# Graph attention layer: edge convolution, edge scores, segment softmax, node update

A Trainium2 kernel in raw Bass, and a series of changes to it. Each change is traced through the code, then its result is given.

The kernel runs a graph layer as a series of passes: edge convolution with segment maxima, edge scoring, a softmax numerator, segment sums and a final node update. Inside each pass every engine it uses has its own instruction stream, and in all but the softmax and sum passes `in_steps` runs its stages as a software pipeline in which a stage with lag L handles window n-L at step n, in the listed order, with peeled first steps, a `Fori` loop and a tail. Most buffers have two slots chosen by `t` (or `s`); some have as many as the unroll factor `U`, which is 4 in `score_pass` and 6 in `node_pass`. Inside a pass counting semaphores carry all ordering between engines, so a slot may be rewritten only when some wait, direct or earlier on the same engine's stream, covers its last reader on another engine. PSUM banks hold the transposes and products, and gathers and scatters are indirect DMAs from the GpSimd queue.

## The inputs

The reference program's inputs, by name, type and shape:

~~~text
x: float32 [100000, 128]
src: int32 [50000]
dst: int32 [50000]
edge_type_64: int32 [50000]
L0_gnn_W1_in: float32 [256, 128]
L0_gnn_b1_in: float32 [128]
L0_gnn_W2_in: float32 [128, 128]
L0_gnn_b2_in: float32 [128]
L0_gnn_W1_hid: float32 [256, 128]
L0_gnn_b1_hid: float32 [128]
L0_gnn_W2_hid: float32 [128, 128]
L0_gnn_b2_hid: float32 [128]
L0_gnn_W1_out: float32 [256, 128]
L0_gnn_b1_out: float32 [128]
L0_gnn_W2_out: float32 [128, 128]
L0_gnn_b2_out: float32 [128]
L1_gnn_rel_embed_weight: float32 [64, 128]
L1_gnn_W: float32 [128, 128]
~~~

## The kernel

This version passes the check below. Parts that the changes do not touch are left out, as marked.

~~~python
import concourse.bass as bass
from concourse import mybir
from contextlib import ExitStack
F32 = mybir.dt.float32
I32 = mybir.dt.int32
ALU = mybir.AluOpType
ACT = mybir.ActivationFunctionType
AX = mybir.AxisListType
P = 128
TILES = 4
WIN = TILES * P
PIECE = 8
SUM_W = P + 4
SKIP = float(1 << 20)
HUGE = 3.0e38
EPS = 1e-5
RELATIONS = 64
def window(ap, w):
    return ap[bass.ds(w, 1)].rearrange("o p n -> (o p) n")
def hold(eng, go, sem, value):
    if not isinstance(value, int):
        value = eng.to_reg(value)
        eng.wait_ge(go, 1)
    eng.wait_ge(sem, value)
def later(i):
    return not isinstance(i, int) or i > 0
def in_steps(eng, count, unroll, *stages):
    deepest = max(lag for _, lag in stages)
    peeled = 1 + -(-deepest // unroll)
    def step(i, s):
        for stage, lag in stages:
            r, t = i + (s - lag) // unroll, (s - lag) % unroll
            if not isinstance(i, int) or 0 <= r * unroll + t < count:
                stage(r, t)
    for n in range(peeled * unroll):
        step(n // unroll, n % unroll)
    with eng.Fori(peeled, count // unroll) as i:
        for s in range(unroll):
            step(i, s)
    for n in range(count // unroll * unroll, count + deepest):
        step(n // unroll, n % unroll)
def edge_conv_pass(nc, tag, consts, *, first, last, dst_row, table_in, x_rows, table_out, f_in, f_out,
# ... lines 43 to 47 left out
    with ctx:
        ctx.enter_context(nc.cleanup_on_exit())
        banks = consts["banks"]
        def sb(name, shape, dt=F32):
            return ctx.enter_context(nc.sbuf_tensor(f"{tag}_{name}", shape, dt))
        def sem(name):
            return nc.alloc_semaphore(f"{tag}_{name}")
# ... lines 55 to 87 left out
        if first:
            xd_stored = [sem(f"xd_stored{s}") for s in (0, 1)]
            stats_ready, mean_var_ready, std_ready = sem("stats_ready"), sem("mean_var_ready"), sem("std_ready")
            rstd_ready, shift_ready, normed_ready = sem("rstd_ready"), sem("shift_ready"), sem("normed_ready")
        else:
            scan_in_loaded = [sem(f"scan_in_loaded{s}") for s in (0, 1)]
# ... lines 94 to 104 left out
        def at(i, s):
            w = i * 2 + s
            return (windows - 1) - w if backward else w
# ... lines 108 to 114 left out
        def _(sp):
# ... lines 116 to 131 left out
            def store(i, s):
# ... lines 133 to 135 left out
                bulk(sp, n, bulk_done)
            in_steps(sp, windows, 2, (load, 0), (store, 4), *([(load_xd, 2)] if last else []))
            for s in (0, 1):
                sp.wait_ge(segmax_stored[s], 16 * rounds)
# ... lines 140 to 143 left out
        def _(pool):
            def gather(i, s):
                n = i * 2 + s
                hold(pool, go, gather_idx_ready, n + 1)
                if later(i):
                    if first:
                        hold(pool, go, normed_ready, n - 1)
                        hold(pool, go, xd_stored[s], 16 * i)
                    else:
                        hold(pool, go, x_transposed, n - 1)
                for k in range(gathers):
                    pool.indirect_dma_start(
                        rows_in[s][:, k, :], None, (x_rows if first else table_in)[:, :],
                        bass.IndirectOffsetOnAxis(ap=gather_idx[s][:, k:k + 1], axis=0)).then_inc(gathered[s], 16)
            def scatter(i, s):
                n = i * 2 + s
                hold(pool, go, scatter_idx_ready, n + 1)
                hold(pool, go, rows_ready, n + 1)
                for k in range(TILES):
                    pool.indirect_dma_start(
                        table_out[:, :], bass.IndirectOffsetOnAxis(ap=scatter_idx[s][:, k:k + 1], axis=0),
                        rows_out[s][:, k, :], None,
                        bounds_check=table_out.shape[0] - 1, oob_is_err=False).then_inc(scattered[s], 16)
            in_steps(pool, windows, 2, (gather, 0), (scatter, 3))
            for s in (0, 1):
                pool.wait_ge(scattered[s], 16 * TILES * rounds)
        @block.vector
        def _(dve):
            dve.wait_ge(weights_in, 5 * 16)
            nc.vector.tensor_tensor(wd[:, :], w1a[:, :], w1b[:, :], ALU.subtract).then_inc(wd_ready, 1)
            def next_indices(i, s):
                n = i * 2 + s
                if later(i):
# ... lines 177 to 181 left out
                ins.then_inc(gather_idx_ready, 1)
            def moments(i, s):
                n = i * 2 + s
                dve.wait_ge(gathered[s], 16 * gathers * (i + 1))
                for k in range(gathers):
                    ins = nc.vector.bn_stats(stats[s][:, k, :], rows_in[s][:, k, :])
                ins.then_inc(stats_ready, 1)
                hold(dve, go, stats_ready, n + 1)
                for k in range(gathers):
                    ins = nc.vector.bn_aggr(mean_var[s][:, k, :], stats[s][:, k, :])
                ins.then_inc(mean_var_ready, 1)
            def scale_and_shift(i, s):
                n = i * 2 + s
                dve.wait_ge(std_ready, n + 1)
                nc.vector.reciprocal(rstd[s][:, :], std[s][:, :]).then_inc(rstd_ready, 1)
                dve.wait_ge(rstd_ready, n + 1)
                nc.vector.scalar_tensor_tensor(shift[s][:, :], mean_var[s][:, :, 0], -1.0, rstd[s][:, :],
                                               ALU.mult, ALU.mult).then_inc(shift_ready, 1)
            def masks(i, s):
                n = i * 2 + s
                dve.wait_ge(drow_in[s], 16 * (i + 1))
                beside = drow[s][:, 2:] if backward else drow[s][:, :WIN]
                nc.vector.tensor_tensor(keep[s][:, :], drow[s][:, 1:WIN + 1], beside, ALU.is_equal).then_inc(keep_ready, 1)
                if last:
                    dve.wait_ge(keep_ready, n + 1)
                    nc.vector.tensor_scalar(penalty[s][:, :], keep[s][:, :], -1.0, HUGE, ALU.add, ALU.mult).then_inc(penalty_ready, 1)
            def spread(i, s):
                n = i * 2 + s
                dve.wait_ge(scan_in_loaded[s], 16 * (i + 1))
# ... lines 211 to 245 left out
            if first:
                in_steps(dve, windows, 2, (moments, 2), (maxima, 4), (scale_and_shift, 2), (rows, 4), (masks, 2),
                         (next_indices, 0))
            else:
                in_steps(dve, windows, 2, (maxima, 4), (rows, 4), (masks, 2), (spread, 2), (next_indices, 0))
        @block.scalar
        def _(act):
            act.wait_ge(weights_in, 5 * 16)
            def roots(i, s):
                n = i * 2 + s
                act.wait_ge(mean_var_ready, n + 1)
                nc.scalar.activation(std[s][:, :], mean_var[s][:, :, 1], ACT.Sqrt, bias=eps_col[:, :]).then_inc(std_ready, 1)
                act.dma_start(window(xd_stream, at(i, s)),
                              rows_in[s][:, TILES:, :].rearrange("p k f -> p (k f)")).then_inc(xd_stored[s], 16)
            def normalise(i, s):
                n = i * 2 + s
                act.wait_ge(shift_ready, n + 1)
                if later(i):
                    act.wait_ge(x_transposed, n - 1)
                for k in range(gathers):
                    ins = nc.scalar.activation(normed[s][:, k, :], rows_in[s][:, k, :], ACT.Relu,
                                               bias=shift[s][:, k:k + 1], scale=rstd[s][:, k:k + 1])
                ins.then_inc(normed_ready, 1)
            def move_x(i, s):
                n = i * 2 + s
# ... lines 271 to 289 left out
            if first:
                in_steps(act, windows, 2, (roots, 0), (layer2, 2), (layer1, 1), (normalise, 0), (move_x, 0))
            else:
                in_steps(act, windows, 2, (layer2, 2), (layer1, 1), (move_x, 0))
        @block.tensor
        def _(pe):
            def turn_x(i, s):
                n = i * 2 + s
                if first:
                    pe.wait_ge(normed_ready, n + 1)
                else:
                    pe.wait_ge(gathered[s], 16 * gathers * (i + 1))
# ... lines 302 to 317 left out
            def layer2(i, s):
# ... lines 319 to 322 left out
                nc.tensor.matmul(ps_value[:, :], w2[:, :], hidden[s][:, :], start=True, stop=True).then_inc(value_summed, 1)
            def turn_maxima(i, s):
                n = i * 2 + s
                pe.wait_ge(segmax_ready, n + 1)
# ... lines 327 to 332 left out
            pe.wait_ge(wd_ready, 1)
            in_steps(pe, windows, 2, (layer2, 2), (layer1, 1), (turn_maxima, 2), (turn_x, 0))
def score_pass(nc, consts, *, dst_row, type_row, x1_table, f_in, xd_stream, et_stream, rel, scores, windows):
    ctx = ExitStack()
    with ctx:
        ctx.enter_context(nc.cleanup_on_exit())
        banks = consts["banks"]
        def sb(name, shape, dt=F32):
            return ctx.enter_context(nc.sbuf_tensor(f"sc_{name}", shape, dt))
        def sem(name):
            return nc.alloc_semaphore(f"sc_{name}")
        SIDES = 2 * TILES
# ... lines 345 to 355 left out
        U = 4
# ... lines 357 to 376 left out
        gather_idx_ready = sem("gather_idx_ready")
        normed_ready, arg_summed, tanh_ready = sem("normed_ready"), sem("arg_summed"), sem("tanh_ready")
        product_ready, score_ready = sem("product_ready"), sem("score_ready")
        def at(i, s):
            return (windows - 1) - (i * U + s)
        def names(i, s):
            return i * U + s, s % 2, i * (U // 2) + s // 2, later(i) or s > 1
# ... lines 384 to 386 left out
        def _(sp):
            sp.dma_start(rel_sb[:, :], rel).then_inc(rel_in, 16)
            def load_destinations(i, s):
                n, t, before, reused = names(i, s)
                if reused:
                    hold(sp, go, keep_ready, n - 1)
                sp.dma_start(drow[t][:, :], window(dst_row, at(i, s)).to_broadcast([P, WIN + 2])).then_inc(drow_in[t], 16)
            def load_maxima(i, s):
                n, t, before, reused = names(i, s)
                if reused:
                    hold(sp, go, full_ready, n - 1)
                sp.dma_start(scan_in[t][:, :], window(f_in, at(i, s))).then_inc(scan_in_loaded[t], 16)
            def load_xd(i, s):
                n, t, before, reused = names(i, s)
                if reused:
                    hold(sp, go, xt_ready, n - 1)
                sp.dma_start(xd[t][:, :], window(xd_stream, at(i, s))).then_inc(xd_in[t], 16)
            def load_relations(i, s):
                n, t, before, reused = names(i, s)
                if reused:
                    hold(sp, go, onehot_ready, n - 1)
                sp.dma_start(trow[t][:, :], window(type_row, at(i, s)).to_broadcast([RELATIONS, WIN])).then_inc(trow_in[t], 16)
            def store(i, s):
                n, t, before, reused = names(i, s)
                hold(sp, go, normed_ready, n + 1)
                sp.dma_start(window(et_stream, at(i, s)),
                             normed[t][:, TILES:, :].rearrange("p k f -> p (k f)")).then_inc(et_stored[t], 16)
            in_steps(sp, windows, U, (load_destinations, 0), (load_maxima, 1), (load_xd, 2), (load_relations, 2), (store, 6))
            for t in (0, 1):
                sp.wait_ge(et_stored[t], 16 * (windows // 2))
        @block.gpsimd
        def _(pool):
            def gather(i, s):
                n, t, before, reused = names(i, s)
                hold(pool, go, gather_idx_ready, n + 1)
                if later(i):
                    hold(pool, go, normed_ready, n - (U - 1))
                for k in range(TILES):
                    pool.indirect_dma_start(
                        sides[s][:, k, :], None, x1_table[:, :],
                        bass.IndirectOffsetOnAxis(ap=gather_idx[t][:, k:k + 1], axis=0)).then_inc(gathered[t], 16)
            def roots(i, s):
                n, t, before, reused = names(i, s)
                hold(pool, go, var_ready, n + 1)
                nc.gpsimd.tensor_tensor(rstd[t][:, :], var_eps[t][:, :], consts["minus_half"][:, :], ALU.pow).then_inc(rstd_ready, 1)
            in_steps(pool, windows, U, (gather, 0), (roots, 2))
        @block.vector
        def _(dve):
            def next_indices(i, s):
                n, t, before, reused = names(i, s)
                if reused:
                    hold(dve, go, gathered[t], 16 * TILES * before)
                nc.vector.tensor_copy(gather_idx[t][:, :], consts["src_all"][:, bass.ds(at(i, s) * TILES, TILES)]).then_inc(gather_idx_ready, 1)
            def masks(i, s):
                n, t, before, reused = names(i, s)
                dve.wait_ge(drow_in[t], 16 * (before + 1))
                if reused:
                    dve.wait_ge(penalty_ready, n - 1)
                nc.vector.tensor_tensor(keep[t][:, :], drow[t][:, 1:WIN + 1], drow[t][:, 2:], ALU.is_equal).then_inc(keep_ready, 1)
            def relations(i, s):
                n, t, before, reused = names(i, s)
                dve.wait_ge(trow_in[t], 16 * (before + 1))
                if reused:
                    dve.wait_ge(arg_summed, n - 1)
                nc.vector.tensor_scalar(onehot[t][:, :], trow[t][:, :], relation_col[:, :], None, ALU.is_equal).then_inc(onehot_ready, 1)
            def spread(i, s):
                n, t, before, reused = names(i, s)
                dve.wait_ge(scan_in_loaded[t], 16 * (before + 1))
                dve.wait_ge(penalty_ready, n + 1)
                if reused:
                    dve.wait_ge(full_transposed, n - 1)
                if later(i) or s:
                    dve.wait_ge(full_ready, n)
                nc.vector.tensor_tensor_scan(full[t][:, ::-1], penalty[t][:, ::-1], scan_in[t][:, ::-1],
                                             full[1 - t][:, 0:1] if later(i) or s else 0.0,
                                             ALU.add, ALU.max).then_inc(full_ready, 1)
            def moments(i, s):
                n, t, before, reused = names(i, s)
                dve.wait_ge(full_transposed, n + 1)
                dve.wait_ge(xd_in[t], 16 * (before + 1))
                if later(i):
                    dve.wait_ge(normed_ready, n - (U - 1))
                nc.vector.tensor_tensor(sides[s][:, TILES:, :].rearrange("p k f -> p (k f)"), ps_full[t][:, :], xd[t][:, :],
                                        ALU.add).then_inc(xt_ready, 1)
                dve.wait_ge(gathered[t], 16 * TILES * (before + 1))
                for k in range(TILES):
                    nc.vector.bn_stats(stats[t][:, k, :], sides[s][:, k, :])
                dve.wait_ge(xt_ready, n + 1)
                for k in range(TILES, SIDES):
                    ins = nc.vector.bn_stats(stats[t][:, k, :], sides[s][:, k, :])
                ins.then_inc(stats_ready, 1)
                hold(dve, go, stats_ready, n + 1)
                for k in range(SIDES):
                    ins = nc.vector.bn_aggr(mean_var[t][:, k, :], stats[t][:, k, :])
                ins.then_inc(mean_var_ready, 1)
                dve.wait_ge(mean_var_ready, n + 1)
                if reused:
                    dve.wait_ge(rstd_ready, n - 1)
                nc.vector.tensor_scalar(var_eps[t][:, :], mean_var[t][:, :, 1], EPS, None, ALU.add).then_inc(var_ready, 1)
            def shifts(i, s):
                n, t, before, reused = names(i, s)
                dve.wait_ge(rstd_ready, n + 1)
                if reused:
                    dve.wait_ge(normed_ready, n - 1)
                nc.vector.scalar_tensor_tensor(shift[t][:, :], mean_var[t][:, :, 0], -1.0, rstd[t][:, :],
                                               ALU.mult, ALU.mult).then_inc(shift_ready, 1)
            def score(i, s):
                n, t, before, reused = names(i, s)
                dve.wait_ge(tanh_ready, n + 1)
                nc.vector.tensor_tensor(product[t][:, :, :].rearrange("p k f -> p (k f)"), tanh_sb[t][:, :],
                                        normed[t][:, TILES:, :].rearrange("p k f -> p (k f)"), ALU.mult).then_inc(product_ready, 1)
                hold(dve, go, product_ready, n + 1)
                nc.vector.tensor_reduce(scores[:, bass.ds(at(i, s) * TILES, TILES)], product[t][:, :, :], AX.X, ALU.add).then_inc(score_ready, 1)
            in_steps(dve, windows, U, (shifts, 5), (moments, 4), (masks, 2), (relations, 4), (spread, 3), (score, 6), (next_indices, 1))
        @block.scalar
        def _(act):
            def penalties(i, s):
                n, t, before, reused = names(i, s)
                act.wait_ge(keep_ready, n + 1)
                if reused:
                    act.wait_ge(full_ready, n - 1)
                nc.scalar.activation(penalty[t][:, :], keep[t][:, :], ACT.Identity, bias=consts["minus_huge"][:, :],
                                     scale=HUGE).then_inc(penalty_ready, 1)
            def normalise(i, s):
                n, t, before, reused = names(i, s)
                act.wait_ge(shift_ready, n + 1)
                if reused:
                    act.wait_ge(arg_summed, n - 1)
                    act.wait_ge(product_ready, n - 1)
                    act.wait_ge(et_stored[t], 16 * before)
                for k in range(SIDES):
                    ins = nc.scalar.activation(normed[t][:, k, :], sides[s][:, k, :], ACT.Relu,
                                               bias=shift[t][:, k:k + 1], scale=rstd[t][:, k:k + 1])
                ins.then_inc(normed_ready, 1)
            def tanhs(i, s):
                n, t, before, reused = names(i, s)
                act.wait_ge(arg_summed, n + 1)
                if reused:
                    act.wait_ge(product_ready, n - 1)
                nc.scalar.activation(tanh_sb[t][:, :], ps_arg[t][:, :], ACT.Tanh).then_inc(tanh_ready, 1)
            in_steps(act, windows, U, (tanhs, 4), (normalise, 3), (penalties, 0))
        @block.tensor
        def _(pe):
            def turn_maxima(i, s):
                n, t, before, reused = names(i, s)
                pe.wait_ge(full_ready, n + 1)
                if reused:
                    pe.wait_ge(xt_ready, n - 1)
                for k in range(TILES):
                    ins = nc.tensor.transpose(ps_full[t][:, k * P:(k + 1) * P], full[t][:, k * P:(k + 1) * P], ident[:, :])
                ins.then_inc(full_transposed, 1)
            def argument(i, s):
                n, t, before, reused = names(i, s)
                pe.wait_ge(normed_ready, n + 1)
                pe.wait_ge(onehot_ready, n + 1)
                if reused:
                    pe.wait_ge(tanh_ready, n - 1)
                nc.tensor.matmul(ps_arg[t][:, :], ident[:, :], normed[t][:, :TILES, :].rearrange("p k f -> p (k f)"),
                                 start=True, stop=False)
                for k in range(TILES):
                    ins = nc.tensor.matmul(ps_arg[t][:, k * P:(k + 1) * P], onehot[t][:, k * P:(k + 1) * P], rel_sb[:, :],
                                           start=False, stop=k == TILES - 1)
                ins.then_inc(arg_summed, 1)
            pe.wait_ge(rel_in, 16)
            in_steps(pe, windows, U, (argument, 2), (turn_maxima, 0))
def softmax_pass(nc, consts, *, scores, weights, edges_padded_from):
    ctx = ExitStack()
    with ctx:
        ctx.enter_context(nc.cleanup_on_exit())
        n = scores.shape[1]
        dst_sb = consts["dst_seg_all"]
        pad = ctx.enter_context(nc.sbuf_tensor("sm_pad", [P, n], F32))
        masked = ctx.enter_context(nc.sbuf_tensor("sm_masked", [P, n], F32))
        largest = ctx.enter_context(nc.sbuf_tensor("sm_largest", [P, 1], F32))
        largest_one = ctx.enter_context(nc.sbuf_tensor("sm_largest_one", [1, 1], F32))
        as_row, on_all = consts["banks"][0][0:1, :P], consts["banks"][1][:, 0:1]
        minus_largest = ctx.enter_context(nc.sbuf_tensor("sm_minus_largest", [P, 1], F32))
        masked_ready = nc.alloc_semaphore("sm_masked_ready")
        largest_ready = nc.alloc_semaphore("sm_largest_ready")
        row_ready = nc.alloc_semaphore("sm_row_ready")
        all_ready = nc.alloc_semaphore("sm_all_ready")
        minus_ready = nc.alloc_semaphore("sm_minus_ready")
        weights_ready = nc.alloc_semaphore("sm_weights_ready")
        go = consts["go"]
        block = ctx.enter_context(nc.Block())
        @block.vector
        def _(dve):
            nc.vector.tensor_scalar(pad[:, :], dst_sb[:, :], float(edges_padded_from), -HUGE, ALU.is_ge, ALU.mult).then_inc(masked_ready, 1)
            dve.wait_ge(masked_ready, 1)
            nc.vector.tensor_tensor(masked[:, :], scores[:, :], pad[:, :], ALU.add).then_inc(masked_ready, 1)
            dve.wait_ge(masked_ready, 2)
            nc.vector.tensor_reduce(largest[:, :], masked[:, :], AX.X, ALU.max).then_inc(largest_ready, 1)
            dve.wait_ge(row_ready, 1)
            nc.vector.tensor_reduce(largest_one[:, :], as_row[:, :], AX.X, ALU.max).then_inc(largest_ready, 1)
            dve.wait_ge(all_ready, 1)
            nc.vector.tensor_scalar(minus_largest[:, :], on_all[:, :], -1.0, None, ALU.mult).then_inc(minus_ready, 1)
        @block.tensor
        def _(pe):
            pe.wait_ge(largest_ready, 1)
            nc.tensor.transpose(as_row[:, :], largest[:, :], consts["ident"][:, :]).then_inc(row_ready, 1)
            pe.wait_ge(largest_ready, 2)
            nc.tensor.matmul(on_all[:, :], consts["ones"][0:1, 0, :P], largest_one[:, :], start=True, stop=True).then_inc(all_ready, 1)
        @block.scalar
        def _(act):
            act.wait_ge(minus_ready, 1)
            nc.scalar.activation(weights[:, :], masked[:, :], ACT.Exp, bias=minus_largest[:, :]).then_inc(weights_ready, 1)
def sum_pass(nc, consts, *, src_row, et_stream, sums_table, weights, windows):
    rounds = windows // 2
    ctx = ExitStack()
    with ctx:
        ctx.enter_context(nc.cleanup_on_exit())
        banks = consts["banks"]
        def sb(name, shape, dt=F32):
            return ctx.enter_context(nc.sbuf_tensor(f"sum_{name}", shape, dt))
        def sem(name):
            return nc.alloc_semaphore(f"sum_{name}")
# ... lines 603 to 627 left out
        def _(sp):
            sp.wait_ge(ones_ready, 2)
            def load(i, s):
                n = i * 2 + s
                if later(i):
                    hold(sp, go, n_later_ready, n - 1)
                sp.dma_start(srow[s][:, :], window(src_row, n).to_broadcast([P, WIN])).then_inc(srow_in[s], 16)
                if later(i):
                    hold(sp, go, weighted_ready, n - 1)
                sp.dma_start(et[s][:, :, :P], window(et_stream, n).rearrange("p (k f) -> p k f", k=TILES)).then_inc(et_in[s], 16)
            load(0, 0)
            load(0, 1)
            with sp.Fori(1, rounds) as i:
                load(i, 0)
                load(i, 1)
# ... lines 643 to 682 left out
        def _(pe):
            def sums(i, s):
                n = i * 2 + s
                pe.wait_ge(equal_ready, n + 1)
                pe.wait_ge(weighted_ready, n + 1)
                if later(i):
                    pe.wait_ge(summed_ready, n - 1)
                for a in range(TILES):
                    for b in range(TILES):
                        ins = nc.tensor.matmul(ps_sum[s][a // 2][:, a % 2, :], equal[s][:, b, a * P:(a + 1) * P],
                                               weighted[s][:, b, :], start=b == 0, stop=b == TILES - 1)
                ins.then_inc(sums_made, 1)
            sums(0, 0)
            sums(0, 1)
            with pe.Fori(1, rounds) as i:
                sums(i, 0)
                sums(i, 1)
        @block.scalar
        def _(act):
            def move_out(i, s):
                n = i * 2 + s
                act.wait_ge(sums_made, n + 1)
                if later(i):
                    act.wait_ge(scattered, 16 * TILES * (n - 1))
                nc.scalar.copy(summed[s][:, 0:2, :], ps_sum[s][0])
                nc.scalar.copy(summed[s][:, 2:4, :], ps_sum[s][1]).then_inc(summed_ready, 1)
            move_out(0, 0)
            move_out(0, 1)
            with act.Fori(1, rounds) as i:
                move_out(i, 0)
                move_out(i, 1)
        @block.gpsimd
        def _(pool):
            def scatter(i, s):
                n = i * 2 + s
                hold(pool, go, idx_ready, n + 1)
                hold(pool, go, summed_ready, n + 1)
                if later(i) or s:
                    hold(pool, go, scattered, 16 * TILES * n)
                for k in range(TILES):
                    pool.indirect_dma_start(
                        sums_table[:, :], bass.IndirectOffsetOnAxis(ap=scatter_idx[s][:, k:k + 1], axis=0),
                        summed[s][:, k, :], None, compute_op=ALU.add).then_inc(scattered, 16)
            scatter(0, 0)
            scatter(0, 1)
            with pool.Fori(1, rounds) as i:
                scatter(i, 0)
                scatter(i, 1)
            pool.wait_ge(scattered, 16 * TILES * windows)
def node_pass(nc, consts, *, x1_table, sums_table, wt, out, nodes):
    rows = P * PIECE
    full_pieces = nodes // rows
    tail = (nodes - full_pieces * rows) // PIECE
    pieces = full_pieces + (1 if tail else 0)
    assert tail * PIECE == nodes - full_pieces * rows
    U = 6
    HALVES = PIECE // TILES
    ctx = ExitStack()
    with ctx:
        ctx.enter_context(nc.cleanup_on_exit())
        banks = consts["banks"]
        def sb(name, shape, slots):
            return [ctx.enter_context(nc.sbuf_tensor(f"n_{name}{s}", shape, F32)) for s in range(slots)]
        def sem(name):
            return nc.alloc_semaphore(f"n_{name}")
# ... lines 748 to 764 left out
        weight_ready, rweight_ready, h_ready = sem("weight_ready"), sem("rweight_ready"), sem("h_ready")
        mean_agg_ready, with_agg_ready = sem("mean_agg_ready"), sem("with_agg_ready")
        turned, transposed_ready, multiplied = sem("turned"), sem("transposed_ready"), sem("multiplied")
        fifth_ready, leaky_ready, result_ready = sem("fifth_ready"), sem("leaky_ready"), sem("result_ready")
# ... lines 769 to 772 left out
        def parts_of(i, s):
            return tail if tail and isinstance(i, int) and i * U + s == full_pieces else P
        def has_before(i, s):
            return later(i) or s > 1
        @block.sync
        def _(sp):
            sp.dma_start(wt_sb[:, :], wt).then_inc(wt_in, 16)
            def load(i, s):
                n, p = i * U + s, parts_of(i, s)
                if later(i):
                    hold(sp, go, result_ready, n - (U - 1))
                sp.dma_start(x1[s][:p, :, :], piece(x1_table, n, p)).then_inc(x1_in[s], 16)
                if later(i):
                    hold(sp, go, mean_agg_ready, n - (U - 1))
                sp.dma_start(sums[s][:p, :, :], piece(sums_table, n, p)).then_inc(sums_in[s], 16)
            def store(i, s):
                n, p = i * U + s, parts_of(i, s)
                hold(sp, go, result_ready, n + 1)
                sp.dma_start(piece(out, n, p), result[s % 2][:p, :, :]).then_inc(stored[s], 16)
            in_steps(sp, pieces, U, (store, 6), (load, 0))
            for s in range(U):
                sp.wait_ge(stored[s], 16 * (-(-(pieces - s) // U)))
        @block.gpsimd
        def _(pool):
            def finish(i, s):
                n, p = i * U + s, parts_of(i, s)
                pool.wait_ge(leaky_ready, n + 1)
                if has_before(i, s):
                    pool.wait_ge(stored[(s - 2) % U], 16 * (i + 1 if s > 1 else i))
                nc.gpsimd.tensor_tensor(result[s % 2][:p, :, :], leaky[s % 2][:p, :, :], x1[s][:p, :, :], ALU.add).then_inc(result_ready, 1)
            def means(i, s):
                n, p, t = i * U + s, parts_of(i, s), s % 2
                pool.wait_ge(rweight_ready, n + 1)
                if has_before(i, s):
                    pool.wait_ge(with_agg_ready, n - 1)
                nc.gpsimd.tensor_tensor(mean_agg[t][:p, :, :], sums[s][:p, :, :P],
                                        rweight[t][:p, :].unsqueeze(2).to_broadcast([p, PIECE, P]), ALU.mult).then_inc(mean_agg_ready, 1)
            in_steps(pool, pieces, U, (means, 0), (finish, 3))
        @block.vector
        def _(dve):
            def moments(i, s):
                n, p, t = i * U + s, parts_of(i, s), s % 2
                dve.wait_ge(x1_in[s], 16 * (i + 1))
                for k in range(PIECE):
                    ins = nc.vector.bn_stats(stats[t][:p, k, :], x1[s][:p, k, :])
                ins.then_inc(stats_ready, 1)
                dve.wait_ge(sums_in[s], 16 * (i + 1))
                nc.vector.tensor_scalar(weight[t][:p, :], sums[s][:p, :, P], 1e-10, None, ALU.add).then_inc(weight_ready, 1)
                hold(dve, go, stats_ready, n + 1)
                for k in range(PIECE):
                    ins = nc.vector.bn_aggr(mean_var[t][:p, k, :], stats[t][:p, k, :])
                ins.then_inc(mean_var_ready, 1)
                dve.wait_ge(weight_ready, n + 1)
                nc.vector.reciprocal(rweight[t][:p, :], weight[t][:p, :]).then_inc(rweight_ready, 1)
            def scale_and_shift(i, s):
                n, p, t = i * U + s, parts_of(i, s), s % 2
                dve.wait_ge(std_ready, n + 1)
                nc.vector.reciprocal(rstd[t][:p, :], std[t][:p, :]).then_inc(rstd_ready, 1)
                dve.wait_ge(rstd_ready, n + 1)
                nc.vector.scalar_tensor_tensor(shift[t][:p, :], mean_var[t][:p, :, 0], -1.0, rstd[t][:p, :],
                                               ALU.mult, ALU.mult).then_inc(shift_ready, 1)
            def attention(i, s):
                n, p, t = i * U + s, parts_of(i, s), s % 2
                dve.wait_ge(h_ready, n + 1)
                dve.wait_ge(mean_agg_ready, n + 1)
                if has_before(i, s):
                    dve.wait_ge(turned, n - 1)
                nc.vector.tensor_tensor(with_agg[t][:p, :, :], mean_agg[t][:p, :, :], h[t][:p, :, :], ALU.add).then_inc(with_agg_ready, 1)
            def leak(i, s):
                n, p, t = i * U + s, parts_of(i, s), s % 2
                dve.wait_ge(fifth_ready, n + 1)
                if has_before(i, s):
                    dve.wait_ge(result_ready, n - 1)
                for b in range(HALVES):
                    ins = nc.vector.tensor_tensor(leaky[t][:p, b * TILES:(b + 1) * TILES, :], ps_o[t][b][:p, :, :],
                                                  fifth[t][:p, b * TILES:(b + 1) * TILES, :], ALU.max)
                ins.then_inc(leaky_ready, 1)
            in_steps(dve, pieces, U, (attention, 2), (moments, 0), (leak, 3), (scale_and_shift, 0))
        @block.scalar
        def _(act):
            def roots(i, s):
                n, p, t = i * U + s, parts_of(i, s), s % 2
                act.wait_ge(mean_var_ready, n + 1)
                nc.scalar.activation(std[t][:p, :], mean_var[t][:p, :, 1], ACT.Sqrt, bias=eps_col[:p, :]).then_inc(std_ready, 1)
            def normalise(i, s):
                n, p, t = i * U + s, parts_of(i, s), s % 2
                act.wait_ge(shift_ready, n + 1)
                if has_before(i, s):
                    act.wait_ge(with_agg_ready, n - 1)
                for k in range(PIECE):
                    ins = nc.scalar.activation(h[t][:p, k, :], x1[s][:p, k, :], ACT.Relu,
                                               bias=shift[t][:p, k:k + 1], scale=rstd[t][:p, k:k + 1])
                ins.then_inc(h_ready, 1)
            def move_turned(i, s):
                n, p, t = i * U + s, parts_of(i, s), s % 2
                act.wait_ge(turned, n + 1)
                if has_before(i, s):
                    act.wait_ge(multiplied, n - 1)
                for b in range(HALVES):
                    ins = nc.scalar.copy(transposed[t][:, b * TILES:(b + 1) * TILES, :p], ps_t[t][b][:, :, :p])
                ins.then_inc(transposed_ready, 1)
            def fifths(i, s):
                n, p, t = i * U + s, parts_of(i, s), s % 2
                act.wait_ge(multiplied, n + 1)
                if has_before(i, s):
                    act.wait_ge(leaky_ready, n - 1)
                for b in range(HALVES):
                    ins = nc.scalar.mul(fifth[t][:p, b * TILES:(b + 1) * TILES, :], ps_o[t][b][:p, :, :], 0.2)
                ins.then_inc(fifth_ready, 1)
            in_steps(act, pieces, U, (roots, 0), (fifths, 3), (move_turned, 2), (normalise, 0))
        @block.tensor
        def _(pe):
            pe.wait_ge(wt_in, 16)
            def turn(i, s):
                n, p, t = i * U + s, parts_of(i, s), s % 2
                pe.wait_ge(with_agg_ready, n + 1)
                if has_before(i, s):
                    pe.wait_ge(transposed_ready, n - 1)
                for k in range(PIECE):
                    ins = nc.tensor.transpose(ps_t[t][k // TILES][:, k % TILES, :p], with_agg[t][:p, k, :], ident[:p, :p])
                ins.then_inc(turned, 1)
            def multiply(i, s):
                n, p, t = i * U + s, parts_of(i, s), s % 2
                pe.wait_ge(transposed_ready, n + 1)
                if has_before(i, s):
                    pe.wait_ge(leaky_ready, n - 1)
                for k in range(PIECE):
                    ins = nc.tensor.matmul(ps_o[t][k // TILES][:p, k % TILES, :], transposed[t][:, k, :p], wt_sb[:, :],
                                           start=True, stop=True)
                ins.then_inc(multiplied, 1)
            in_steps(pe, pieces, U, (multiply, 3), (turn, 2))
def build(nc, x, by_edge, dst_row, src_row, type_row, conv, rel, wt, out):
    nodes = x.shape[0]
    windows = dst_row.shape[0]
    edge_tiles = windows * TILES
    assert windows % 2 == 0
    table_rows = -(-(nodes + 1) // (P * PIECE)) * P * PIECE
    pieces = table_rows // (P * PIECE)
    assert pieces == windows
    node_piece = nodes // windows
    node_tail = nodes - node_piece * windows
    def dram(name, shape):
        return nc.dram_tensor(name, shape, F32, kind="Internal").ap()
# ... lines 916 to 919 left out
    with ctx:
        def sb(name, shape, dt=F32):
            return ctx.enter_context(nc.sbuf_tensor(name, shape, dt))
# ... lines 923 to 936 left out
        go = ctx.enter_context(nc.semaphore("set_up"))
        banks = [ctx.enter_context(nc.psum_tensor(f"bank{b}", [P, WIN], F32)) for b in range(8)]
# ... lines 939 to 945 left out
        with ExitStack() as setup:
            zeros_ready, memset_done = ctx.enter_context(nc.semaphore("zeros_ready")), ctx.enter_context(nc.semaphore("memset_done"))
            iota_done, cleared = ctx.enter_context(nc.semaphore("iota_done")), ctx.enter_context(nc.semaphore("cleared"))
            const_done = ctx.enter_context(nc.semaphore("const_done"))
            by_edge_in, inner_ready = ctx.enter_context(nc.semaphore("by_edge_in")), ctx.enter_context(nc.semaphore("inner_ready"))
            block = setup.enter_context(nc.Block())
            @block.gpsimd
            def _(pool):
                nc.gpsimd.memset(ones[:, :, :], 1.0).then_inc(memset_done, 1)
                nc.gpsimd.iota(spare_i[:, :], [[P, TILES]], base=table_rows, channel_multiplier=1).then_inc(iota_done, 1)
                nc.gpsimd.iota(relation_i[:, :], [[0, 1]], base=0, channel_multiplier=1).then_inc(iota_done, 1)
                pool.wait_ge(memset_done, 1)
                nc.gpsimd.affine_select(ident[:, :], ones[:, 0, :P], [[-1, P]], ALU.is_equal, 0.0, base=0, channel_multiplier=1)
                nc.gpsimd.affine_select(later_mask[:, :, :], ones[:, :, :], [[-P, TILES], [1, WIN]], ALU.is_gt, 0.0,
                                        base=0, channel_multiplier=-1)
            @block.vector
            def _(dve):
                nc.vector.memset(zeros[:, :], 0.0).then_inc(zeros_ready, 1)
                nc.vector.memset(eps_col[:, :], EPS).then_inc(go, 1)
                dve.wait_ge(iota_done, 2)
                nc.vector.tensor_copy(spare_rows[:, :], spare_i[:, :])
                nc.vector.tensor_copy(relation_col[:, :], relation_i[:, :]).then_inc(const_done, 1)
                nc.vector.memset(minus_half[:, :], -0.5)
                nc.vector.memset(minus_huge[:, :], -HUGE)
                dve.wait_ge(by_edge_in, 5 * 16)
                for k, beside in enumerate((next_all, prev_all)):
                    nc.vector.tensor_tensor(inner[k][:, :], dst_seg_all[:, :], beside[:, :], ALU.is_equal).then_inc(inner_ready, 1)
                for k, made in enumerate((ends, firsts)):
                    dve.wait_ge(inner_ready, k + 1)
                    nc.vector.scalar_tensor_tensor(made[:, :], inner[k][:, :], SKIP, dst_seg_all[:, :], ALU.mult, ALU.add)
            @block.sync
            def _(sp):
                for k, t in enumerate((src_all, dst_all, dst_seg_all, next_all, prev_all)):
                    sp.dma_start(t[:, :], by_edge[k]).then_inc(by_edge_in, 16)
                sp.wait_ge(zeros_ready, 1)
                with sp.Fori(0, pieces) as n:
                    clear(sp, table2, n, P, cleared)
                sp.dma_start(x1_table[nodes - node_tail:nodes, :], x[nodes - node_tail:nodes, :]).then_inc(cleared, 16)
                spare = (table_rows - nodes) // PIECE
                sp.dma_start(x1_table[nodes:nodes + spare * PIECE, :].rearrange("(p j) f -> p (j f)", j=PIECE),
                             zeros[:spare, :PIECE * P]).then_inc(cleared, 16)
                sp.dma_start(sums_table[table_rows:, :].rearrange("(p j) f -> p (j f)", j=TILES), zeros[:, :TILES * SUM_W]).then_inc(cleared, 16)
                sp.wait_ge(cleared, 16 * (pieces + 3))
        def copy_x(sp, n, sem):
            size = node_piece * P // 16
# ... lines 991 to 1003 left out
def kernel(x, src, dst, edge_type_64, **p):
# ... lines 1005 to 1034 left out
    ap = {n: nc.dram_tensor(n, a.shape, mybir.dt.from_np(a.dtype), kind="ExternalInput").ap() for n, a in arrays.items()}
    out = nc.dram_tensor("out", x.shape, F32, kind="ExternalOutput").ap()
# ... lines 1037 to 1040 left out
~~~

## The check

Each version is built for the chip and then run in the instruction-level simulator with its race detector on. The run must end, and the outputs must be finite and agree with the reference within bounds. A version can fail by a data race (a PSUM bank conflict among them), a semaphore race, a deadlock, NaN or inf, wrong values, a read of memory that it has not written, or a refusal by the build. The simulator fills memory that was never written with NaN and refuses most reads of bytes that still belong to an earlier tile.

## Change 1, to the kernel above

~~~diff
--- before.py
+++ after.py
@@ -847,7 +847,7 @@
                     ins = nc.vector.tensor_tensor(leaky[t][:p, b * TILES:(b + 1) * TILES, :], ps_o[t][b][:p, :, :],
                                                   fifth[t][:p, b * TILES:(b + 1) * TILES, :], ALU.max)
                 ins.then_inc(leaky_ready, 1)
-            in_steps(dve, pieces, U, (attention, 2), (moments, 0), (leak, 3), (scale_and_shift, 0))
+            in_steps(dve, pieces, U, (scale_and_shift, 1), (moments, 0), (attention, 2), (leak, 4))
         @block.scalar
         def _(act):
             def roots(i, s):
@@ -879,7 +879,7 @@
                 for b in range(HALVES):
                     ins = nc.scalar.mul(fifth[t][:p, b * TILES:(b + 1) * TILES, :], ps_o[t][b][:p, :, :], 0.2)
                 ins.then_inc(fifth_ready, 1)
-            in_steps(act, pieces, U, (roots, 0), (fifths, 3), (move_turned, 2), (normalise, 0))
+            in_steps(act, pieces, U, (normalise, 1), (fifths, 3), (roots, 0), (move_turned, 2))
         @block.tensor
         def _(pe):
             pe.wait_ge(wt_in, 16)
~~~

In `node_pass` the vector engine's stages are reordered, with `scale_and_shift` one step deep and `leak` four, and the scalar engine's are reordered with `normalise` one step deep. Two things are to be checked: whether `means` has finished reading `rweight[t]` before `moments` two pieces later overwrites it, and whether the waits on `std_ready`, `shift_ready` and `leaky_ready` form no cycle in the new order.

The only write of `rweight[t]` is the reciprocal that ends `moments`(n); its reader is `means`(n-2) on GpSimd. `moments` waits on `x1_in`, `sums_in`, `stats_ready` and `weight_ready`. The load behind `sums_in` holds `mean_agg_ready` at `n - (U - 1)`, five back, and for n = 2 not at all.

The covering wait is `dve.wait_ge(mean_agg_ready, n + 1)` in `attention`. Step 2 handles `moments`(2) and `attention`(0), and the list now puts `moments` first. By then the vector engine has passed only `moments`(0) and (1) and `scale_and_shift`(0) and (1), whose `std_ready` goes back to `roots` and `moments`; no GpSimd instruction is in that chain. `moments`(2) can overwrite `rweight[0]` while `means`(0) reads it.

At vector step n, `scale_and_shift`(n-1) needs `roots`(n-1), which follows `normalise`(n-2) and so `scale_and_shift`(n-2), vector step n-1. `leak`(n-4) needs `fifths`(n-4), which needs `leak`(n-6), vector step n-2. Those waits all go back, so no cycle forms; the data race stands.

Verdict: it fails with a data race.

Result: the version failed with a data race.

~~~text
RaceCondition: Single-core race (core 0)
WRITE(n_rweight0) without proper synchronization with prior op READ(n_rweight0) which is Pool instruction #3637, but this WRITE is only synchronized with Pool instructions through #3636.
Prior Instruction I-5971 :  PL TensorTensor wait:S[n_rweight_ready]>=1 out=[dt.float32@n_mean_agg0_set:[[1024, 128], [1, 1024]]] in=[dt.float32@n_sums0_set:[[1056, 128], [132, 8], [1, 128]], dt.float32@n_rweight0_set:[[8, 128], [1, 8], [0, 128]]] op=AluOpType.mult  update:S[n_mean_agg_ready]++1
Current Instruction I-6200 : DVE Reciprocal wait:S[n_weight_ready]>=3 out=[dt.float32@n_rweight0_set:[[8, 128], [1, 8]]] in=[dt.float32@n_weight0_set:[[8, 128], [1, 8]]]  update:S[n_rweight_ready]++1
~~~

## Change 2, to the kernel above

~~~diff
--- before.py
+++ after.py
@@ -428,6 +428,8 @@
             def roots(i, s):
                 n, t, before, reused = names(i, s)
                 hold(pool, go, var_ready, n + 1)
+                if reused:
+                    hold(pool, go, normed_ready, n - 1)
                 nc.gpsimd.tensor_tensor(rstd[t][:, :], var_eps[t][:, :], consts["minus_half"][:, :], ALU.pow).then_inc(rstd_ready, 1)
             in_steps(pool, windows, U, (gather, 0), (roots, 2))
         @block.vector
@@ -475,10 +477,14 @@
                 for k in range(TILES, SIDES):
                     ins = nc.vector.bn_stats(stats[t][:, k, :], sides[s][:, k, :])
                 ins.then_inc(stats_ready, 1)
+            def aggregates(i, s):
+                n, t, before, reused = names(i, s)
                 hold(dve, go, stats_ready, n + 1)
                 for k in range(SIDES):
                     ins = nc.vector.bn_aggr(mean_var[t][:, k, :], stats[t][:, k, :])
                 ins.then_inc(mean_var_ready, 1)
+            def variances(i, s):
+                n, t, before, reused = names(i, s)
                 dve.wait_ge(mean_var_ready, n + 1)
                 if reused:
                     dve.wait_ge(rstd_ready, n - 1)
@@ -490,14 +496,17 @@
                     dve.wait_ge(normed_ready, n - 1)
                 nc.vector.scalar_tensor_tensor(shift[t][:, :], mean_var[t][:, :, 0], -1.0, rstd[t][:, :],
                                                ALU.mult, ALU.mult).then_inc(shift_ready, 1)
-            def score(i, s):
+            def products(i, s):
                 n, t, before, reused = names(i, s)
                 dve.wait_ge(tanh_ready, n + 1)
                 nc.vector.tensor_tensor(product[t][:, :, :].rearrange("p k f -> p (k f)"), tanh_sb[t][:, :],
                                         normed[t][:, TILES:, :].rearrange("p k f -> p (k f)"), ALU.mult).then_inc(product_ready, 1)
+            def score(i, s):
+                n, t, before, reused = names(i, s)
                 hold(dve, go, product_ready, n + 1)
                 nc.vector.tensor_reduce(scores[:, bass.ds(at(i, s) * TILES, TILES)], product[t][:, :, :], AX.X, ALU.add).then_inc(score_ready, 1)
-            in_steps(dve, windows, U, (shifts, 5), (moments, 4), (masks, 2), (relations, 4), (spread, 3), (score, 6), (next_indices, 1))
+            in_steps(dve, windows, U, (moments, 4), (relations, 4), (aggregates, 4), (next_indices, 1), (variances, 4),
+                     (spread, 3), (masks, 2), (products, 6), (shifts, 4), (score, 6))
         @block.scalar
         def _(act):
             def penalties(i, s):
@@ -548,7 +557,7 @@
                                            start=False, stop=k == TILES - 1)
                 ins.then_inc(arg_summed, 1)
             pe.wait_ge(rel_in, 16)
-            in_steps(pe, windows, U, (argument, 2), (turn_maxima, 0))
+            in_steps(pe, windows, U, (argument, 3), (turn_maxima, 0))
 def softmax_pass(nc, consts, *, scores, weights, edges_padded_from):
     ctx = ExitStack()
     with ctx:
@@ -823,6 +832,8 @@
                     ins = nc.vector.bn_aggr(mean_var[t][:p, k, :], stats[t][:p, k, :])
                 ins.then_inc(mean_var_ready, 1)
                 dve.wait_ge(weight_ready, n + 1)
+                if has_before(i, s):
+                    dve.wait_ge(mean_agg_ready, n - 1)
                 nc.vector.reciprocal(rweight[t][:p, :], weight[t][:p, :]).then_inc(rweight_ready, 1)
             def scale_and_shift(i, s):
                 n, p, t = i * U + s, parts_of(i, s), s % 2
@@ -847,7 +858,7 @@
                     ins = nc.vector.tensor_tensor(leaky[t][:p, b * TILES:(b + 1) * TILES, :], ps_o[t][b][:p, :, :],
                                                   fifth[t][:p, b * TILES:(b + 1) * TILES, :], ALU.max)
                 ins.then_inc(leaky_ready, 1)
-            in_steps(dve, pieces, U, (attention, 2), (moments, 0), (leak, 3), (scale_and_shift, 0))
+            in_steps(dve, pieces, U, (scale_and_shift, 1), (moments, 0), (attention, 2), (leak, 4))
         @block.scalar
         def _(act):
             def roots(i, s):
@@ -879,7 +890,7 @@
                 for b in range(HALVES):
                     ins = nc.scalar.mul(fifth[t][:p, b * TILES:(b + 1) * TILES, :], ps_o[t][b][:p, :, :], 0.2)
                 ins.then_inc(fifth_ready, 1)
-            in_steps(act, pieces, U, (roots, 0), (fifths, 3), (move_turned, 2), (normalise, 0))
+            in_steps(act, pieces, U, (normalise, 1), (fifths, 3), (roots, 0), (move_turned, 2))
         @block.tensor
         def _(pe):
             pe.wait_ge(wt_in, 16)
~~~

Stages of `score_pass` and `node_pass` are split, reordered and given new depths, and `roots` and `moments` gain waits on `normed_ready` and `mean_agg_ready`. Two things are to be checked: whether every reader of `rstd[t]` and `rweight[t]` has finished before the next write to that slot, and whether the two added waits can always be met in the new stage orders.

`rstd[t]` is written by `roots`(n) and last read by `shifts`(n-2) and `normalise`(n-2). The added `hold(pool, go, normed_ready, n - 1)` needs the increment on the last of the eight activations of `normalise`(n-2), which had itself waited for `shift_ready` n-1, so both readers are done. `rweight[t]` is read only by `means`(n-2), whose increment brings `mean_agg_ready` to n-1, the count awaited before the reciprocal.

At vector step k, `shifts`(k-4) needs `roots`(k-4). Its `var_ready` comes from `variances`(k-4), earlier in that step. Its added wait needs `normalise`(k-6), hence `shifts`(k-6) and `products`(k-8), both vector step k-2. `products`(k-6) needs `argument`(k-6), tensor step k-3, behind `turn_maxima`(k-4) and so `spread`(k-4), vector step k-1.

In `node_pass`, `means`(n-2) needs `moments`(n-2) and `attention`(n-4), and follows `finish`(n-6), which needs `leak`(n-6). All three stand at vector step n-2, two before `moments`(n). Both added waits are met.

Verdict: it passes the check.

Result: the version passed the check.

## Change 3, to the kernel above

~~~diff
--- before.py
+++ after.py
@@ -428,6 +428,8 @@
             def roots(i, s):
                 n, t, before, reused = names(i, s)
                 hold(pool, go, var_ready, n + 1)
+                if reused:
+                    hold(pool, go, normed_ready, n - 1)
                 nc.gpsimd.tensor_tensor(rstd[t][:, :], var_eps[t][:, :], consts["minus_half"][:, :], ALU.pow).then_inc(rstd_ready, 1)
             in_steps(pool, windows, U, (gather, 0), (roots, 2))
         @block.vector
@@ -497,7 +499,7 @@
                                         normed[t][:, TILES:, :].rearrange("p k f -> p (k f)"), ALU.mult).then_inc(product_ready, 1)
                 hold(dve, go, product_ready, n + 1)
                 nc.vector.tensor_reduce(scores[:, bass.ds(at(i, s) * TILES, TILES)], product[t][:, :, :], AX.X, ALU.add).then_inc(score_ready, 1)
-            in_steps(dve, windows, U, (shifts, 5), (moments, 4), (masks, 2), (relations, 4), (spread, 3), (score, 6), (next_indices, 1))
+            in_steps(dve, windows, U, (shifts, 5), (score, 7), (spread, 3), (moments, 4), (masks, 2), (relations, 4), (next_indices, 1))
         @block.scalar
         def _(act):
             def penalties(i, s):
@@ -807,7 +809,7 @@
                     pool.wait_ge(with_agg_ready, n - 1)
                 nc.gpsimd.tensor_tensor(mean_agg[t][:p, :, :], sums[s][:p, :, :P],
                                         rweight[t][:p, :].unsqueeze(2).to_broadcast([p, PIECE, P]), ALU.mult).then_inc(mean_agg_ready, 1)
-            in_steps(pool, pieces, U, (means, 0), (finish, 3))
+            in_steps(pool, pieces, U, (finish, 4), (means, 0))
         @block.vector
         def _(dve):
             def moments(i, s):
@@ -847,7 +849,7 @@
                     ins = nc.vector.tensor_tensor(leaky[t][:p, b * TILES:(b + 1) * TILES, :], ps_o[t][b][:p, :, :],
                                                   fifth[t][:p, b * TILES:(b + 1) * TILES, :], ALU.max)
                 ins.then_inc(leaky_ready, 1)
-            in_steps(dve, pieces, U, (attention, 2), (moments, 0), (leak, 3), (scale_and_shift, 0))
+            in_steps(dve, pieces, U, (scale_and_shift, 1), (attention, 2), (leak, 4), (moments, 0))
         @block.scalar
         def _(act):
             def roots(i, s):
@@ -879,7 +881,7 @@
                 for b in range(HALVES):
                     ins = nc.scalar.mul(fifth[t][:p, b * TILES:(b + 1) * TILES, :], ps_o[t][b][:p, :, :], 0.2)
                 ins.then_inc(fifth_ready, 1)
-            in_steps(act, pieces, U, (roots, 0), (fifths, 3), (move_turned, 2), (normalise, 0))
+            in_steps(act, pieces, U, (normalise, 1), (roots, 0), (fifths, 3), (move_turned, 2))
         @block.tensor
         def _(pe):
             pe.wait_ge(wt_in, 16)
~~~

`roots` gains a wait on `normed_ready`, and stages in `score_pass` and `node_pass` are reordered, with `score` now seven steps deep and `finish` and `leak` four. Two things are to be checked: whether `score` and `normalise` never wait on each other in a cycle through `product_ready` and `tanh_ready`, and whether `means` has read `rweight[t]` before `moments` rewrites it.

`score`(n) stands at vector step n+7 and needs `tanhs`(n), scalar step n+4. That needs `argument`(n), hence `normalise`(n), scalar step n+3, and `relations`(n), vector step n+4. `normalise`(n) and `tanhs`(n) wait for `product_ready` n-1, from `score`(n-2) at vector step n+5, and `normalise`(n) for `shifts`(n), also n+5. What waits behind `normalise`(n) first appears at vector step n+6: `spread`(n+3) through `penalties`(n+3), and `moments`(n+2) through `turn_maxima`(n+2). No cycle closes. The hold added to `roots`(n) needs `normalise`(n-2), whose vector inputs end at step n+3; `shifts`(n), which needs `roots`(n), is at n+5.

`rweight[t]` is rewritten at the end of `moments`(n) after `means`(n-2) read it. Vector step n lists `attention`(n-2) before `moments`(n), and its `dve.wait_ge(mean_agg_ready, n + 1)` asks n-1, the increment of `means`(n-2). That stage follows `finish`(n-6), which needs `leak`(n-6), and needs `moments`(n-2), both vector step n-2. The wait is met, and the read ends before the write.

Verdict: it passes the check.

Result: the version passed the check.

## Change 4, on top of change 3

~~~diff
--- before.py
+++ after.py
@@ -428,8 +428,6 @@
             def roots(i, s):
                 n, t, before, reused = names(i, s)
                 hold(pool, go, var_ready, n + 1)
-                if reused:
-                    hold(pool, go, normed_ready, n - 1)
                 nc.gpsimd.tensor_tensor(rstd[t][:, :], var_eps[t][:, :], consts["minus_half"][:, :], ALU.pow).then_inc(rstd_ready, 1)
             in_steps(pool, windows, U, (gather, 0), (roots, 2))
         @block.vector
@@ -550,7 +548,7 @@
                                            start=False, stop=k == TILES - 1)
                 ins.then_inc(arg_summed, 1)
             pe.wait_ge(rel_in, 16)
-            in_steps(pe, windows, U, (argument, 2), (turn_maxima, 0))
+            in_steps(pe, windows, U, (argument, 3), (turn_maxima, 0))
 def softmax_pass(nc, consts, *, scores, weights, edges_padded_from):
     ctx = ExitStack()
     with ctx:
~~~

In `score_pass` the wait on `normed_ready` is removed from `roots`, and `argument` moves from two steps deep to three on the tensor engine. Two things are to be checked: whether in every window the remaining waits order the `normalise` reads of `rstd[t]` before `roots` rewrites it, and whether `score` at depth seven still receives `tanh_ready` without a cycle of waits.

`normalise`(n-2) reads `rstd[t]` and brings `normed_ready` to n-1; `roots`(n) now holds only `var_ready`, from `moments`(n). Let W be `windows`. Up to n = W-3, `gather`(n+2) ahead of `roots`(n) holds `normed_ready` at n-1. At n = W-2 that gather is dropped, but `spread`(W-1) precedes `moments`(W-2) in vector step W+2 and needs `penalties`(W-1), which follows `normalise`(W-4) in a queue that the Trainium skill's page "PSUM — Partial Sum Buffer" calls strict FIFO.

At n = W-1 there is neither. `normed_ready` W-2 is needed. In vector step W+3, `shifts`(W-2) asks W-3, and `score`(W-4) reaches `tanhs`(W-4), just ahead of `normalise`(W-3). `moments`(W-1) waits for `turn_maxima`(W-1), whose tensor step now begins with `argument`(W-4), asking W-3. `roots`(W-1) can overwrite the slot during the read: a data race.

`score`(n), vector step n+7, needs `argument`(n), tensor step n+3, behind `spread`(n+2) and `shifts`(n), vector step n+5. No cycle closes there.

Verdict: it fails with a data race.

Result: the version failed with a data race.

~~~text
RaceCondition: Single-core race (core 0)
WRITE(sc_rstd1) without proper synchronization with prior op READ(sc_rstd1) which is Activation instruction #2914, but this WRITE is only synchronized with Activation instructions through #2913.
Prior Instruction I-4924 : ACT Activation wait:S[sc_et_stored1]>=752 out=[dt.float32@sc_normed1_set:[[1024, 128], [1, 128]]] in=[dt.float32@sc_sides3_set:[[1024, 128], [1, 128]], dt.float32@sc_shift1_set:[[8, 128], [1, 1]], dt.float32@sc_rstd1_set:[[8, 128], [1, 1]], 0] func=ActivationFunctionType.Relu 
Current Instruction I-3701 :  PL TensorTensor wait:S[sc_var_ready]>=98 out=[dt.float32@sc_rstd1_set:[[8, 128], [1, 8]]] in=[dt.float32@sc_var_eps1_set:[[8, 128], [1, 8]], dt.float32@minus_half_set:[[8, 128], [1, 8]]] op=AluOpType.pow  update:S[sc_rstd_ready]++1
~~~
